# A change to a kernel

A Trainium2 kernel in raw Bass. Each change is traced through the code before it is run; then its result is given, and at the end why.

## The inputs

From the reference program:

~~~python
kernel_name = 'mk_conv_preact_d1_conv_nhwc768_8fdda3'
_drawn_inputs = setup_inputs
def setup_inputs(seed: int = 0):
    np.random.seed(seed)
    _w = jnp.asarray
    def _rec_inputs():
        import jax
        import jax.numpy as jnp
        _gk = jax.random.key(seed)
        x = 7.572e-06 + 1 * jax.random.normal(jax.random.fold_in(_gk, 1), (64, 14, 14, 768), jnp.float32)
        return x
    x = _rec_inputs()
    def _L0_conv_setup():
        import jax, jax.numpy as jnp
        import numpy as np
        B, H, W = (64, 14, 14)
        DIM, NH, LORA = (768, 12, 4)
        HD = DIM // NH
        key = jax.random.key(seed)
        ks = jax.random.split(key, 12)
        s = 0.02
        return {'x': jax.random.normal(ks[0], (B, H, W, DIM), dtype=jnp.float32), 'qkv_w': jax.random.normal(ks[1], (3 * DIM, DIM), dtype=jnp.float32) * s, 'qkv_b': jax.random.normal(ks[2], (3 * DIM,), dtype=jnp.float32) * s, 'proj_w': jax.random.normal(ks[3], (DIM, DIM), dtype=jnp.float32) * s, 'proj_b': jax.random.normal(ks[4], (DIM,), dtype=jnp.float32) * s, 'la_q': jax.random.normal(ks[5], (LORA, DIM), dtype=jnp.float32) * s, 'lb_q': jax.random.normal(ks[6], (DIM, LORA), dtype=jnp.float32) * s, 'la_v': jax.random.normal(ks[7], (LORA, DIM), dtype=jnp.float32) * s, 'lb_v': jax.random.normal(ks[8], (DIM, LORA), dtype=jnp.float32) * s, 'rel_pos_h': jax.random.normal(ks[9], (2 * H - 1, HD), dtype=jnp.float32) * s, 'rel_pos_w': jax.random.normal(ks[10], (2 * W - 1, HD), dtype=jnp.float32) * s}
    _L0_conv_all = _L0_conv_setup()
    _L0_conv_in = {k: v for k, v in _L0_conv_all.items() if k in ('qkv_w', 'qkv_b', 'proj_w', 'proj_b', 'la_q', 'lb_q', 'la_v', 'lb_v', 'rel_pos_h', 'rel_pos_w', )}
    del _L0_conv_all
    return {
        "x": x,
        "L0_conv_qkv_w": _L0_conv_in["qkv_w"],
        "L0_conv_qkv_b": _L0_conv_in["qkv_b"],
        "L0_conv_proj_w": _L0_conv_in["proj_w"],
        "L0_conv_proj_b": _L0_conv_in["proj_b"],
        "L0_conv_la_q": _L0_conv_in["la_q"],
        "L0_conv_lb_q": _L0_conv_in["lb_q"],
        "L0_conv_la_v": _L0_conv_in["la_v"],
        "L0_conv_lb_v": _L0_conv_in["lb_v"],
        "L0_conv_rel_pos_h": _L0_conv_in["rel_pos_h"],
        "L0_conv_rel_pos_w": _L0_conv_in["rel_pos_w"],
    }
def setup_inputs(seed=0):
    import zlib
    import numpy as np
    out = dict(_drawn_inputs(seed))
    spreads = {}
    factors = {'L0_conv_qkv_b': 5.121,
     'L0_conv_proj_b': 2.778,
     'L0_conv_la_q': 8.0,
     'L0_conv_lb_q': 8.0,
     'L0_conv_la_v': 8.0,
     'L0_conv_lb_v': 8.0,
     'L0_conv_rel_pos_h': 8.0,
     'L0_conv_rel_pos_w': 8.0}
    for name, (base, spread) in spreads.items():
        noise = np.random.default_rng([zlib.crc32(name.encode()), seed]).standard_normal(out[name].shape)
        drawn = base * np.exp(spread * noise) if base else spread * noise
        out[name] = jnp.asarray(drawn.astype(out[name].dtype))
    for name, factor in factors.items():
        out[name] = (out[name] * factor).astype(out[name].dtype)
    return out
~~~

## The kernel

This version passes the check below. Parts that the changes do not touch are left out, as marked.

~~~python
from contextlib import ExitStack
import concourse.bass as bass
from concourse import mybir
F32 = mybir.dt.float32
F16 = mybir.dt.float16
U32 = mybir.dt.uint32
ALU = mybir.AluOpType
ACT = mybir.ActivationFunctionType
AX = mybir.AxisListType
RMAX = bass.bass_isa.ReduceOp.max
B, H, W, C = 64, 14, 14, 768
NH, HD = 12, 64
LORA = 4
GROUPS = 32
EPS = 1e-5
PAIRS = B // 2
TOK = H * W
HALF = TOK // 2
NT = 2 * TOK
CT = C // 128
HP = NH // 2
GP = C // GROUPS // CT
SW = H * 2 * HP
RC = 3
RCH = (H + RC - 1) // RC
REL_ONE = 4096.0
REL_EXP = float(8.0 / REL_ONE)
SCALE = HD ** -0.5
PHASE1 = [("Q", 0, 0), ("S", 1, 5, 1), ("T", 1, 5, 0), ("N", 1, 5, 1), ("P", 1, 4, 1),
          ("Q", 0, 1), ("Q", 0, 2), ("P", 1, 5, 0), ("T", 1, 5, 1), ("Q", 0, 3), ("P", 1, 5, 1), ("Q", 0, 4),
          ("Q", 0, 5), ("Y", 1, 0), ("R", 0, 0), ("Y", 1, 1), ("Z", 1, 0), ("R", 0, 1),
          ("Y", 1, 2), ("Z", 1, 1), ("R", 0, 2), ("Y", 1, 3), ("Z", 1, 2), ("R", 0, 3), ("R", 0, 4),
          ("K", 0, 0), ("Z", 1, 3), ("Y", 1, 4), ("Y", 1, 5), ("Z", 1, 4),
          ("S", 0, 0, 0), ("N", 0, 0, 0), ("V", 0, 0), ("Z", 1, 5), ("VX", 0, 0)]
NEXT = {
# ... lines 36 to 54 left out
MIDDLE = PHASE1 + phase2("pe")
ACT_ORDER = PHASE1 + phase2("act")
DVE_ORDER = [PHASE1[1], PHASE1[0]] + PHASE1[2:] + phase2("dve")
RING_KINDS = ("Q", "K", "V", "VX", "R", "Y", "Z", "X", "G")
RING_STEPS = [s for s in MIDDLE if s[0] in RING_KINDS]
PER_PAIR = {"Q": 6, "K": 6, "V": 6, "VX": 6, "R": RCH, "Y": 6, "Z": 6, "X": 6, "G": 2}
def ring_bank(step):
    n = RING_STEPS.index(step)
    return (n + (n >= RING_STEPS.index(("Q", 0, 2))) + (n >= RING_STEPS.index(("Q", 0, 4)))) % 3
def ring_before(order, before, n):
    bank = ring_bank(order[n])
    for s in reversed(order[:n]):
        if s[0] in RING_KINDS and ring_bank(s) == bank:
            return s, 0
    for s in reversed(before):
        if s[0] in RING_KINDS and ring_bank(s) == bank:
            return s, 1
    return None, 0
class Turn:
    def __init__(self, q, par, half):
        self.q, self.par, self.half = q, par, half
    def of(self, old):
        if old == 0:
            return self
        if self.par == 0:
            return Turn(self.q - old, 1, self.half - (1 if old == 1 else 0))
        return Turn(self.q - old, 0, self.half + (1 if old == -1 else 0))
def wait(eng, sem, per, q, k):
    if isinstance(q, int):
        if per * q + k > 0:
            eng.wait_ge(sem, per * q + k)
    else:
        eng.wait_ge(sem, q * per + k)
def walk(eng, steps, middle, loop_pairs):
    first = [s for s in middle if s[1] != 1]
    last = [s for s in middle if s[1] != -1]
    lead = [s for s in middle if s[1] == -1]
    tail = [s for s in middle if s[1] == 1]
    steps("lead", lead, [], Turn(-1, 1, -1))
    steps("first", first, lead, Turn(0, 0, 0))
# ... lines 95 to 98 left out
    steps("last", last, middle, Turn(n, n % 2, n // 2))
    steps("tail", tail, last, Turn(n + 1, (n + 1) % 2, (n + 1) // 2))
def build(nc, x, qkv_w, qkv_b, proj_w, proj_b, la_q, lb_q, la_v, lb_v, rel_h, rel_w, out, pairs=PAIRS):
    V, A, T, G = nc.vector, nc.scalar, nc.tensor, nc.gpsimd
    with ExitStack() as keep:
        def sb(stack, name, shape, dt):
            return stack.enter_context(nc.sbuf_tensor(name, shape, dt))
        w_hi = sb(keep, "w_hi", [128, CT, 4 * C], F16)
        w_lo = sb(keep, "w_lo", [128, CT, 4 * C], F16)
        rt_hi = sb(keep, "rt_hi", [128, 2, H, 64], F16)
        rt_lo = sb(keep, "rt_lo", [128, 2, H, 64], F16)
        k_one = sb(keep, "k_one", [128, 2, 2, NT], F16)
        k_two = sb(keep, "k_two", [128, 2, 2, NT], F16)
        ident = sb(keep, "ident", [128, 128], F32)
# ... lines 113 to 115 left out
        inv = sb(keep, "inv", [128, 5], F32)
        exp_scale = sb(keep, "exp_scale", [128, 1], F32)
        neg_scale = sb(keep, "neg_scale", [128, 1], F32)
        rel_scale = sb(keep, "rel_scale", [128, 1], F32)
        rel_hi_scale = sb(keep, "rel_hi_scale", [128, 1], F32)
        y_scale = sb(keep, "y_scale", [128, 1], F32)
        x_sb = sb(keep, "x_sb", [HALF, 2, 4, C], F32)
        x_in = [keep.enter_context(nc.semaphore(f"x_in{i}")) for i in range(2)]
        x_rows = x.rearrange("(n b) h w c -> (n b h w) c", b=2).rearrange("(n t p) c -> n p t c", t=4, p=HALF)
        prepare(nc, locals())
        attend(nc, locals(), pairs)
    return nc
def prepare(nc, g):
    V, A, T, G, sb = g["V"], g["A"], g["T"], g["G"], g["sb"]
    w_hi, w_lo, rt_hi, rt_lo, k_one = g["w_hi"], g["w_lo"], g["rt_hi"], g["rt_lo"], g["k_one"]
    ident, gmean, bias, pw, inv = g["ident"], g["gmean"], g["bias"], g["pw"], g["inv"]
    NR = 2 * H - 1
    with ExitStack() as own:
        stage = sb(own, "stage", [128, 24, C], F32)
        la = sb(own, "la", [LORA, 2, C], F32)
        lbT = sb(own, "lbT", [LORA, 2, C], F32)
        rel = sb(own, "rel", [NR, 2, 2, HD], F32)
        pick = sb(own, "pick", [NR, H, H], F32)
        rel16 = sb(own, "rel16", [128, 2, 2, TOK], F16)
        onehot = sb(own, "onehot", [128, TOK], F16)
        mx = sb(own, "mx", [128, 5], F32)
        bmx = sb(own, "bmx", [128, 4], F32)
        tile_mx = sb(own, "tile_mx", [128, 2 * CT], F32)
        top = sb(own, "top", [128, 5], F32)
        expo = sb(own, "expo", [128, 5], U32)
        tmp = sb(own, "tmp", [128, 1], F32)
        mask = sb(own, "mask", [128, 1], F32)
        ring = own.enter_context(nc.psum_tensor("prep_ring", [128, 4, 512], F32))
        lora_ps = own.enter_context(nc.psum_tensor("lora_ps", [128, 4, 512], F32))
        sem = lambda name: own.enter_context(nc.semaphore(name))
# ... lines 151 to 153 left out
        pool_step, consts_made, maxima, reduced, scaled = (
            sem("pool_step"), sem("consts_made"), sem("maxima"), sem("reduced"), sem("scaled"))
        dve_step = sem("dve_step")
        turned, hi_made, lo_made = sem("turned"), sem("hi_made"), sem("lo_made")
        rel_ps_done, rel_hi_made, rel_lo_made = sem("rel_ps_done"), sem("rel_hi_made"), sem("rel_lo_made")
# ... lines 159 to 162 left out
        def _(sp):
            sp.dma_start(la[:, 0, :], g["la_q"]).then_inc(lora_in, 16)
            sp.dma_start(la[:, 1, :], g["la_v"]).then_inc(lora_in, 16)
            sp.dma_start(lbT[:, 0, :], g["lb_q"].rearrange("c r -> r c"),
                         allow_slow_non_contiguous=True).then_inc(lora_in, 16)
            sp.dma_start(lbT[:, 1, :], g["lb_v"].rearrange("c r -> r c"),
                         allow_slow_non_contiguous=True).then_inc(lora_in, 16)
            for i, src in ((0, g["qkv_w"][0:C]), (1, g["qkv_w"][C:2 * C]), (3, g["proj_w"]),
                           (2, g["qkv_w"][2 * C:3 * C])):
                sp.dma_start(stage[:, CT * i:CT * i + CT, :],
                             src.rearrange("(j p) c -> p j c", p=128)).then_inc(w_in[i], 16)
            sp.dma_start(g["x_sb"][:, 0], g["x_rows"][0]).then_inc(g["x_in"][0], 16)
        @block.scalar
        def _(act):
            act.dma_start(bias[:, 0:18], g["qkv_b"].rearrange("(j p) -> p j", p=128),
                          allow_slow_non_contiguous=True).then_inc(small_in, 16)
            act.dma_start(bias[:, 18:24], g["proj_b"].rearrange("(j p) -> p j", p=128),
                          allow_slow_non_contiguous=True).then_inc(small_in, 16)
            for copy in range(2):
                act.dma_start(rel[:, 0, copy, :], g["rel_h"]).then_inc(small_in, 16)
                act.dma_start(rel[:, 1, copy, :], g["rel_w"]).then_inc(small_in, 16)
            act.wait_ge(scaled, 1)
            for n, (grp, t, j0) in enumerate(turns):
                act.wait_ge(turned, n + 1)
                A.activation(w_hi[:, t, 128 * j0:128 * j0 + 384], ring[:, n % 4, 0:384], ACT.Copy,
                             scale=inv[:, grp:grp + 1]).then_inc(hi_made, 1)
            act.wait_ge(rel_ps_done, 1)
            for ax in range(2):
                A.activation(rel16[:, 0, ax, :], lora_ps[:, ax, 0:TOK], ACT.Copy,
                             scale=inv[:, 4:5]).then_inc(rel_hi_made, 1)
        @block.gpsimd
        def _(pool):
            count = [0]
            def step(ins):
                count[0] += 1
                ins.then_inc(pool_step, 1)
                pool.wait_ge(pool_step, count[0])
            step(G.memset(ident[:, :], 0.0))
            step(G.affine_select(out=ident[:, :], in_=ident[:, :], compare_op=ALU.not_equal, fill=1.0, base=0,
                                 pattern=[[-1, 128]], channel_multiplier=1))
            step(G.memset(gmean[:, :], 1.0 / GP))
            view = gmean[:, :].rearrange("p (a b) -> p a b", b=GP)
            step(G.affine_select(out=view, in_=view, compare_op=ALU.is_ge, fill=0.0, base=0,
                                 pattern=[[-GP, 128 // GP], [0, GP]], channel_multiplier=1))
            step(G.affine_select(out=view, in_=view, compare_op=ALU.is_ge, fill=0.0, base=GP - 1,
                                 pattern=[[GP, 128 // GP], [0, GP]], channel_multiplier=-1))
            step(G.memset(pick[:, :, :], 0.0))
            step(G.affine_select(out=pick[:, :, :], in_=pick[:, :, :], compare_op=ALU.not_equal, fill=1.0,
                                 base=1 - H, pattern=[[-1, H], [1, H]], channel_multiplier=1))
            step(G.memset(onehot[:, :], 0.0))
            for quad in range(4):
                view = onehot[:, :].rearrange("p (h w) -> p h w", h=H)
                pattern = [[-1, H], [0, W]] if quad % 2 == 0 else [[0, H], [-1, W]]
                for part in range(2):
                    step(G.affine_select(out=view, in_=view, compare_op=ALU.not_equal, fill=REL_ONE,
                                         base=-(32 * quad + 16 * part), pattern=pattern, channel_multiplier=1))
            step(G.memset(mask[:, :], 0.0))
            for at in range(16, 128, 16):
                step(G.affine_select(out=mask[:, :], in_=mask[:, :], compare_op=ALU.is_ge,
                                     fill=float(at // 16 % 2), base=at - 1, pattern=[[0, 1]],
                                     channel_multiplier=-1))
            G.memset(mx[:, :], 0.0).then_inc(consts_made, 1)
            pool.wait_ge(maxima, 1)
            G.partition_all_reduce(top[:, :], mx[:, :], 128, RMAX).then_inc(reduced, 1)
            pool.wait_ge(reduced, 1)
            for slot in range(2):
                for image in range(2):
                    keys = slice(TOK * image, TOK * image + TOK)
                    step(G.tensor_copy(k_one[64:128, slot, 0, keys], onehot[64:128, :]))
                    step(G.tensor_copy(k_one[0:64, slot, 1, keys], onehot[0:64, :]))
        @block.vector
        def _(dve):
            count = [0]
            def step(ins):
                count[0] += 1
                ins.then_inc(dve_step, 1)
                dve.wait_ge(dve_step, count[0])
            V.memset(expo[:, :], 0x7F800000)
            V.memset(rt_hi[:, :, :, :], 0.0)
            step(V.memset(rt_lo[:, :, :, :], 0.0))
            dve.wait_ge(consts_made, 1)
            def maximum(i):
                V.tensor_reduce(mx[:, i:i + 1], stage[:, CT * i:CT * i + CT, :], AX.XY, ALU.max,
                                apply_absolute_value=True)
# ... lines 247 to 277 left out
            step(V.scalar_tensor_tensor(g["exp_scale"][:, :], pw[:, 0:1], SCALE, pw[:, 1:2], ALU.mult, ALU.mult))
            step(V.tensor_scalar(g["neg_scale"][:, :], g["exp_scale"][:, :], -1.0, None, ALU.mult))
            step(V.scalar_tensor_tensor(g["rel_scale"][:, :], pw[:, 4:5], REL_EXP, inv[:, 1:2], ALU.mult, ALU.mult))
            step(V.tensor_tensor(g["rel_hi_scale"][:, :], g["rel_scale"][:, :], mask[:, :], ALU.mult))
            step(V.tensor_tensor(g["y_scale"][:, :], pw[:, 3:4], pw[:, 2:3], ALU.mult))
            V.tensor_copy(tmp[:, :], pw[:, 0:1]).then_inc(scaled, 1)
            for n, (grp, t, j0) in enumerate(turns):
                dve.wait_ge(hi_made, n + 1)
                V.scalar_tensor_tensor(w_lo[:, t, 128 * j0:128 * j0 + 384], ring[:, n % 4, 0:384],
                                       inv[:, grp:grp + 1], w_hi[:, t, 128 * j0:128 * j0 + 384],
                                       ALU.mult, ALU.subtract).then_inc(lo_made, 1)
            for ax in range(2):
                dve.wait_ge(rel_hi_made, ax + 1)
                V.scalar_tensor_tensor(rel16[:, 1, ax, :], lora_ps[:, ax, 0:TOK], inv[:, 4:5],
                                       rel16[:, 0, ax, :], ALU.mult, ALU.subtract).then_inc(rel_lo_made, 1)
            dve.wait_ge(rel_lo_made, 2)
            for part, table in enumerate((rt_hi, rt_lo)):
                for head in range(2):
                    for at in (32 * head, 32 * head + 16):
                        rows = slice(64 * head, 64 * head + 64)
                        V.tensor_copy(table[rows, :, :, at:at + H],
                                      rel16[rows, part, :, :].rearrange("p a (r k) -> p a r k", r=H))
        @block.tensor
        def _(pe):
            pe.wait_ge(lora_in, 16 * 4)
            for n, j in enumerate(lora_tiles):
                if n >= 2:
                    pe.wait_ge(merged, n - 1)
                which, jj = n // CT, n % CT
                for half in range(2):
                    last = T.matmul(lora_ps[:, 2 * (n % 2) + half, 0:384],
                                    lbT[:, which, 128 * jj:128 * jj + 128],
                                    la[:, which, 384 * half:384 * half + 384], start=True, stop=True)
                last.then_inc(lora_done, 1)
            pe.wait_ge(merged, 12)
            pe.wait_ge(small_in, 16 * 6)
            pe.wait_ge(pool_step, 7)
            for ax in range(2):
                last = T.matmul(lora_ps[:, ax, 0:TOK], rel[:, ax, :, :].rearrange("r c d -> r (c d)"),
                                pick[:, :, :].rearrange("r a b -> r (a b)"), start=True, stop=True)
            last.then_inc(rel_ps_done, 1)
            pe.wait_ge(w_in[1], 16)
            pe.wait_ge(w_in[3], 16)
            for n, (grp, t, j0) in enumerate(turns):
                if n >= 4:
                    pe.wait_ge(lo_made, n - 3)
                for i in range(3):
                    if grp < 3:
                        src = stage[:, j0 + i, :].rearrange("p (a b) -> p b a", b=CT)[:, t, :]
                    else:
                        src = stage[:, j0 + i, 128 * t:128 * t + 128]
                    last = T.transpose(ring[:, n % 4, 128 * i:128 * i + 128], src, ident[:, :])
                last.then_inc(turned, 1)
def attend(nc, g, pairs):
    V, A, T, G, sb = g["V"], g["A"], g["T"], g["G"], g["sb"]
    w_hi, w_lo, rt_hi, rt_lo = g["w_hi"], g["w_lo"], g["rt_hi"], g["rt_lo"]
    k_one, k_two = g["k_one"], g["k_two"]
    ident, gmean, bias = g["ident"], g["gmean"], g["bias"]
    exp_scale, neg_scale, rel_scale, rel_hi_scale, y_scale = (
        g["exp_scale"], g["neg_scale"], g["rel_scale"], g["rel_hi_scale"], g["y_scale"])
    x_sb, x_in, x_rows = g["x_sb"], g["x_in"], g["x_rows"]
    out_rows = g["out"].rearrange("(n b) h w c -> (n b h w) c", b=2).rearrange("(n t p) c -> n p t c", t=4, p=HALF)
    with ExitStack() as own:
        S = lambda name, shape, dt: sb(own, name, shape, dt)
        sem = lambda name: own.enter_context(nc.semaphore(name))
        xT = S("xT", [128, CT, NT], F32)
        xn_hi = S("xn_hi", [128, 2, CT, NT], F16)
        xn_lo = S("xn_lo", [128, 2, CT, NT], F16)
        q_one = S("q_one", [128, 2, HP, NT], F16)
        q_two = S("q_two", [128, 2, HP, NT], F16)
        rel_sb = S("rel_sb", [128, HP, NT], F16)
        rel_part = S("rel_part", [128, 2, RC * SW], F16)
        vT = S("vT", [128, 2, NT], F32)
        v_hi = S("v_hi", [HALF, 2, 4, 128], F16)
        v_lo = S("v_lo", [HALF, 2, 4, 128], F16)
# ... lines 353 to 367 left out
        var_eps = S("var_eps", [128, 2], F32)
        rstd = S("rstd", [128, 2], F32)
        minus_half = S("minus_half", [128, 2], F32)
        ring = own.enter_context(nc.psum_tensor("ring", [128, 3, 512], F32))
        score = own.enter_context(nc.psum_tensor("score", [128, 2, 512], F32))
        pT = own.enter_context(nc.psum_tensor("pT", [128, 2, 512], F32))
        o_ps = own.enter_context(nc.psum_tensor("o_ps", [128, 512], F32))
        y_out = [sem("y_out0"), sem("y_out1")]
        q_copied, rel_copied, k_copied = sem("q_copied"), sem("rel_copied"), sem("k_copied")
        y_sb_free = sem("y_sb_free")
        done = {k: sem(f"done_{k}") for k in RING_KINDS}
        read = {k: sem(f"read_{k}") for k in RING_KINDS}
        hi_made = {k: sem(f"hi_made_{k}") for k in ("Q", "K", "VX", "R")}
# ... lines 381 to 390 left out
        def _(sp):
            def load(turn):
                q = turn.q
                if not (isinstance(q, int) and q < 2):
                    wait(sp, read["Z"], 6, q - 2, 6)
                sp.dma_start(x_sb[:, turn.par], x_rows[q]).then_inc(x_in[turn.par], 16)
            def store(turn, m):
                wait(sp, read["Z"], 6, turn.q, m + 1)
                sp.dma_start(out_rows[turn.q][:, :, 128 * m:128 * m + 128],
                             y_sb[:, m % 2]).then_inc(y_out[m % 2], 16)
            def copy_q_hi(turn):
                wait(sp, hi_made["Q"], 6, turn.q, 6)
                sp.dma_start(q_two[64:128, 0], q_one[0:64, 0]).then_inc(q_copied, 16)
                sp.dma_start(q_two[0:64, 1], q_one[64:128, 1]).then_inc(q_copied, 16)
            def copy_rel(turn):
                wait(sp, read["R"], RCH, turn.q, RCH)
                for head in range(2):
                    for ax in range(2):
                        at = 64 * (1 - head) + 32 * ax
                        sp.dma_start(q_one[at:at + 32, head],
                                     rel_sb[64 * ax + 32 * head:64 * ax + 32 * head + 32]).then_inc(rel_copied, 16)
            def copy_k_hi(turn, k):
                wait(sp, hi_made["K"], 6, turn.q, k + 1)
                for head in range(2):
                    rows = slice(64 * head, 64 * head + 64)
                    sp.dma_start(k_two[rows, k % 2, head], k_one[rows, k % 2, head]).then_inc(k_copied, 16)
            def steps(phase, order, before, turn):
                if phase not in ("lead", "tail"):
                    copy_q_hi(turn)
                if phase not in ("lead", "first"):
                    for m in range(3):
                        store(turn.of(1), m)
                if phase not in ("lead", "tail"):
                    copy_rel(turn)
                    copy_k_hi(turn, 0)
                if phase not in ("lead", "first"):
                    for m in range(3, 6):
                        store(turn.of(1), m)
                if phase not in ("lead", "last", "tail"):
                    load(turn.of(-1))
                if phase not in ("lead", "tail"):
                    if phase != "first":
                        for slot in range(2):
                            wait(sp, y_out[slot], 48, turn.q, 0)
                    sp.sem_inc(y_sb_free, 1)
                    for k in range(1, HP):
                        copy_k_hi(turn, k)
            walk(sp, steps, MIDDLE, pairs - 2)
            for slot in range(2):
                sp.wait_ge(y_out[slot], 16 * 3 * pairs)
        @block.tensor
        def _(pe):
            def steps(phase, order, before, turn):
                for n, step in enumerate(order):
# ... lines 445 to 461 left out
                    elif kind == "VX":
                        wait(pe, read["V"], 6, t.q, k + 1)
                        for i in range(4):
                            last = T.transpose(ring[0:HALF, bank, 128 * i:128 * i + 128],
                                               vT[:, k % 2, HALF * i:HALF * i + HALF], ident[:, :])
                        last.then_inc(done[kind], 1)
                    elif kind == "R":
                        if k == 0:
                            wait(pe, read["Q"], 6, t.q, 6)
                        T.matmul(ring[:, bank, 0:2], w_hi[:, 0, 0:128], w_hi[:, 0, 0:2], start=True, stop=True)
                        for i, row in enumerate(range(RC * k, min(RC * k + RC, H))):
                            for part, (tab, qq) in enumerate(((rt_hi, q_one), (rt_hi, q_two), (rt_lo, q_one))):
                                for ax in range(2):
                                    for head in range(2):
                                        rows = slice(64 * head, 64 * head + 64)
                                        to = slice(64 * ax + 32 * head, 64 * ax + 32 * head + 32)
                                        grid = qq[rows, head].rearrange("p a (b h w) -> p (a b) h w", b=2, h=H)
                                        mov = grid[:, :, row, :] if ax == 0 else grid[:, :, :, row]
                                        last = T.matmul(ring[to, bank, SW * i:SW * i + SW],
                                                        tab[rows, ax, row, 32 * head:32 * head + 32], mov,
                                                        start=(part == 0), stop=(part == 2))
                        last.then_inc(done[kind], 1)
                    elif kind == "S":
                        unit = 2 * k + step[3]
                        if unit == 0:
                            wait(pe, q_copied, 32, t.q, 32)
                            wait(pe, rel_copied, 64, t.q, 64)
                        wait(pe, read["K"], 6, t.q, k + 1)
                        wait(pe, k_copied, 192, t.q, 32 * k + 32)
                        wait(pe, exps_done, 12, t.q, unit)
                        c0 = TOK * step[3]
# ... lines 493 to 556 left out
        def _(act):
            def steps(phase, order, before, turn):
                for step in order:
# ... lines 560 to 573 left out
                    elif kind == "VX":
                        wait(act, done[kind], 6, t.q, k + 1)
                        if not (phase == "first" and k < 2):
                            wait(act, pv_done, 12, t.q, 2 * k - 2)
                        A.activation(v_hi[:, k % 2].rearrange("p a b -> p (a b)"), ring[0:HALF, bank, :],
                                     ACT.Copy).then_inc(hi_made[kind], 1)
                    elif kind == "R":
                        wait(act, done[kind], RCH, t.q, k + 1)
                        wait(act, read["R"], RCH, t.q, max(k - 1, 0))
                        n = SW * min(RC, H - RC * k)
                        A.activation(rel_part[:, k % 2, 0:n], ring[:, bank, 0:n], ACT.Copy,
                                     scale=rel_hi_scale[:, :]).then_inc(hi_made[kind], 1)
                    elif kind == "N":
                        unit = 2 * k + step[3]
                        wait(act, neg_max_made, 12, t.q, unit + 1)
                        for i in range(4):
                            head, half = i // 2, i % 2
# ... lines 591 to 623 left out
        def _(pool):
            def steps(phase, order, before, turn):
                for step in order:
                    if step[0] == "G" and step[2] == 1:
                        t = turn.of(step[1])
                        wait(pool, read["G"], 2, t.q, 2)
                        G.tensor_tensor(rstd[:, :], var_eps[:, :], minus_half[:, :], ALU.pow).then_inc(rstd_made, 1)
                    elif step[0] == "H":
                        t = turn.of(step[1])
                        wait(pool, xn_hi_made, 3, t.q, step[2] + 1)
                        two = slice(2 * step[2], 2 * step[2] + 2)
                        G.tensor_tensor(xn_lo[:, t.par, two], xT[:, two, :], xn_hi[:, t.par, two],
                                        ALU.subtract).then_inc(xn_lo_made, 1)
            G.memset(minus_half[:, :], -0.5).then_inc(minus_half_made, 1)
            pool.wait_ge(minus_half_made, 1)
            walk(pool, steps, ACT_ORDER, pairs - 2)
        @block.vector
        def _(dve):
            def steps(phase, order, before, turn):
                for n, step in enumerate(order):
# ... lines 644 to 659 left out
                    elif kind == "VX":
                        wait(dve, hi_made[kind], 6, t.q, k + 1)
                        V.tensor_tensor(v_lo[:, k % 2].rearrange("p a b -> p (a b)"), ring[0:HALF, bank, :],
                                        v_hi[:, k % 2].rearrange("p a b -> p (a b)"),
                                        ALU.subtract).then_inc(read[kind], 1)
                    elif kind == "R":
                        wait(dve, hi_made[kind], RCH, t.q, k + 1)
                        n_rows = min(RC, H - RC * k)
                        for ax in range(2):
                            rows = slice(64 * ax, 64 * ax + 64)
                            grid = rel_sb[rows, :, :].rearrange("p a (b h w) -> p (a b) h w", b=2, h=H)
                            for i in range(n_rows):
                                line = RC * k + i
                                to = grid[:, :, line, :] if ax == 0 else grid[:, :, :, line]
                                cols = slice(SW * i, SW * i + SW)
                                last = V.scalar_tensor_tensor(
                                    to, ring[rows, bank, cols].rearrange("p (g w) -> p g w", w=W),
                                    rel_scale[rows, :],
                                    rel_part[rows, k % 2, cols].rearrange("p (g w) -> p g w", w=W),
                                    ALU.mult, ALU.subtract)
                        last.then_inc(read[kind], 1)
                    elif kind == "S":
                        unit = 2 * k + step[3]
# ... lines 683 to 727 left out
                        V.tensor_copy(mean[:, :], ring[:, bank, 0:2]).then_inc(read["G"], 1)
# ... lines 729 to 736 left out
                        V.tensor_scalar(var_eps[:, :], ring[:, bank, 0:2], EPS, None, ALU.add).then_inc(read["G"], 1)
# ... lines 738 to 746 left out
_INS = ["x", "L0_conv_qkv_w", "L0_conv_qkv_b", "L0_conv_proj_w", "L0_conv_proj_b", "L0_conv_la_q",
        "L0_conv_lb_q", "L0_conv_la_v", "L0_conv_lb_v", "L0_conv_rel_pos_h", "L0_conv_rel_pos_w"]
def kernel(**inputs):
# ... lines 750 to 754 left out
    for name in _INS:
        a = np.ascontiguousarray(inputs[name])
        arrays[f"in_{name}"] = a
        args.append(nc.dram_tensor(f"in_{name}", a.shape, mybir.dt.from_np(a.dtype), kind="ExternalInput").ap())
    args.append(nc.dram_tensor("out_0", (B, H, W, C), F32, kind="ExternalOutput").ap())
# ... lines 760 to 763 left out
~~~

## The check

Each version is built for the chip and then run in the instruction-level simulator with its race detector on. The run must end, and the outputs must be finite and agree with the reference within bounds. A version can fail by a data race, a semaphore race, a deadlock, NaN or inf, wrong values, a read of memory that it has not written, or a refusal by the build. The simulator fills memory that was never written with NaN and refuses most reads of bytes that still belong to an earlier tile.

## Change 1, to the kernel above

~~~diff
--- before.py
+++ after.py
@@ -21,15 +21,15 @@
 HP = NH // 2
 GP = C // GROUPS // CT
 SW = H * 2 * HP
-RC = 3
-RCH = (H + RC - 1) // RC
+NR = 2 * H - 1
+ROW = H * SW
 REL_ONE = 4096.0
 REL_EXP = float(8.0 / REL_ONE)
 SCALE = HD ** -0.5
 PHASE1 = [("Q", 0, 0), ("S", 1, 5, 1), ("T", 1, 5, 0), ("N", 1, 5, 1), ("P", 1, 4, 1),
-          ("Q", 0, 1), ("Q", 0, 2), ("P", 1, 5, 0), ("T", 1, 5, 1), ("Q", 0, 3), ("P", 1, 5, 1), ("Q", 0, 4),
-          ("Q", 0, 5), ("Y", 1, 0), ("R", 0, 0), ("Y", 1, 1), ("Z", 1, 0), ("R", 0, 1),
-          ("Y", 1, 2), ("Z", 1, 1), ("R", 0, 2), ("Y", 1, 3), ("Z", 1, 2), ("R", 0, 3), ("R", 0, 4),
+          ("Q", 0, 1), ("Q", 0, 2), ("P", 1, 5, 0), ("T", 1, 5, 1), ("R", 0, 0), ("Q", 0, 3), ("P", 1, 5, 1),
+          ("R", 0, 1), ("Q", 0, 4), ("R", 0, 2), ("Q", 0, 5), ("R", 0, 3), ("Y", 1, 0), ("R", 0, 4),
+          ("Y", 1, 1), ("R", 0, 5), ("Z", 1, 0), ("Y", 1, 2), ("Z", 1, 1), ("Y", 1, 3), ("Z", 1, 2),
           ("K", 0, 0), ("Z", 1, 3), ("Y", 1, 4), ("Y", 1, 5), ("Z", 1, 4),
           ("S", 0, 0, 0), ("N", 0, 0, 0), ("V", 0, 0), ("Z", 1, 5), ("VX", 0, 0)]
 NEXT = {
@@ -57,10 +57,10 @@
 DVE_ORDER = [PHASE1[1], PHASE1[0]] + PHASE1[2:] + phase2("dve")
 RING_KINDS = ("Q", "K", "V", "VX", "R", "Y", "Z", "X", "G")
 RING_STEPS = [s for s in MIDDLE if s[0] in RING_KINDS]
-PER_PAIR = {"Q": 6, "K": 6, "V": 6, "VX": 6, "R": RCH, "Y": 6, "Z": 6, "X": 6, "G": 2}
+PER_PAIR = {"Q": 6, "K": 6, "V": 6, "VX": 6, "R": 6, "Y": 6, "Z": 6, "X": 6, "G": 2}
 def ring_bank(step):
     n = RING_STEPS.index(step)
-    return (n + (n >= RING_STEPS.index(("Q", 0, 2))) + (n >= RING_STEPS.index(("Q", 0, 4)))) % 3
+    return (n + (n >= RING_STEPS.index(("Q", 0, 2)))) % 3
 def ring_before(order, before, n):
     bank = ring_bank(order[n])
     for s in reversed(order[:n]):
@@ -105,8 +105,8 @@
             return stack.enter_context(nc.sbuf_tensor(name, shape, dt))
         w_hi = sb(keep, "w_hi", [128, CT, 4 * C], F16)
         w_lo = sb(keep, "w_lo", [128, CT, 4 * C], F16)
-        rt_hi = sb(keep, "rt_hi", [128, 2, H, 64], F16)
-        rt_lo = sb(keep, "rt_lo", [128, 2, H, 64], F16)
+        rt_hi = sb(keep, "rt_hi", [128, 2, 32], F16)
+        rt_lo = sb(keep, "rt_lo", [128, 2, 32], F16)
         k_one = sb(keep, "k_one", [128, 2, 2, NT], F16)
         k_two = sb(keep, "k_two", [128, 2, 2, NT], F16)
         ident = sb(keep, "ident", [128, 128], F32)
@@ -117,10 +117,10 @@
         exp_scale = sb(keep, "exp_scale", [128, 1], F32)
         neg_scale = sb(keep, "neg_scale", [128, 1], F32)
         rel_scale = sb(keep, "rel_scale", [128, 1], F32)
-        rel_hi_scale = sb(keep, "rel_hi_scale", [128, 1], F32)
         y_scale = sb(keep, "y_scale", [128, 1], F32)
         x_sb = sb(keep, "x_sb", [HALF, 2, 4, C], F32)
         x_in = [keep.enter_context(nc.semaphore(f"x_in{i}")) for i in range(2)]
+        rel_dram = nc.dram_tensor("rel_scratch", (2, 128, ROW), F16, kind="Internal").ap()
         x_rows = x.rearrange("(n b) h w c -> (n b h w) c", b=2).rearrange("(n t p) c -> n p t c", t=4, p=HALF)
         prepare(nc, locals())
         attend(nc, locals(), pairs)
@@ -129,14 +129,11 @@
     V, A, T, G, sb = g["V"], g["A"], g["T"], g["G"], g["sb"]
     w_hi, w_lo, rt_hi, rt_lo, k_one = g["w_hi"], g["w_lo"], g["rt_hi"], g["rt_lo"], g["k_one"]
     ident, gmean, bias, pw, inv = g["ident"], g["gmean"], g["bias"], g["pw"], g["inv"]
-    NR = 2 * H - 1
     with ExitStack() as own:
         stage = sb(own, "stage", [128, 24, C], F32)
         la = sb(own, "la", [LORA, 2, C], F32)
         lbT = sb(own, "lbT", [LORA, 2, C], F32)
         rel = sb(own, "rel", [NR, 2, 2, HD], F32)
-        pick = sb(own, "pick", [NR, H, H], F32)
-        rel16 = sb(own, "rel16", [128, 2, 2, TOK], F16)
         onehot = sb(own, "onehot", [128, TOK], F16)
         mx = sb(own, "mx", [128, 5], F32)
         bmx = sb(own, "bmx", [128, 4], F32)
@@ -144,7 +141,6 @@
         top = sb(own, "top", [128, 5], F32)
         expo = sb(own, "expo", [128, 5], U32)
         tmp = sb(own, "tmp", [128, 1], F32)
-        mask = sb(own, "mask", [128, 1], F32)
         ring = own.enter_context(nc.psum_tensor("prep_ring", [128, 4, 512], F32))
         lora_ps = own.enter_context(nc.psum_tensor("lora_ps", [128, 4, 512], F32))
         sem = lambda name: own.enter_context(nc.semaphore(name))
@@ -188,7 +184,7 @@
                              scale=inv[:, grp:grp + 1]).then_inc(hi_made, 1)
             act.wait_ge(rel_ps_done, 1)
             for ax in range(2):
-                A.activation(rel16[:, 0, ax, :], lora_ps[:, ax, 0:TOK], ACT.Copy,
+                A.activation(rt_hi[:, ax, 0:NR], lora_ps[:, ax, 0:NR], ACT.Copy,
                              scale=inv[:, 4:5]).then_inc(rel_hi_made, 1)
         @block.gpsimd
         def _(pool):
@@ -206,21 +202,13 @@
                                  pattern=[[-GP, 128 // GP], [0, GP]], channel_multiplier=1))
             step(G.affine_select(out=view, in_=view, compare_op=ALU.is_ge, fill=0.0, base=GP - 1,
                                  pattern=[[GP, 128 // GP], [0, GP]], channel_multiplier=-1))
-            step(G.memset(pick[:, :, :], 0.0))
-            step(G.affine_select(out=pick[:, :, :], in_=pick[:, :, :], compare_op=ALU.not_equal, fill=1.0,
-                                 base=1 - H, pattern=[[-1, H], [1, H]], channel_multiplier=1))
             step(G.memset(onehot[:, :], 0.0))
             for quad in range(4):
                 view = onehot[:, :].rearrange("p (h w) -> p h w", h=H)
-                pattern = [[-1, H], [0, W]] if quad % 2 == 0 else [[0, H], [-1, W]]
+                pattern = [[1, H], [0, W]] if quad % 2 == 0 else [[0, H], [1, W]]
                 for part in range(2):
                     step(G.affine_select(out=view, in_=view, compare_op=ALU.not_equal, fill=REL_ONE,
-                                         base=-(32 * quad + 16 * part), pattern=pattern, channel_multiplier=1))
-            step(G.memset(mask[:, :], 0.0))
-            for at in range(16, 128, 16):
-                step(G.affine_select(out=mask[:, :], in_=mask[:, :], compare_op=ALU.is_ge,
-                                     fill=float(at // 16 % 2), base=at - 1, pattern=[[0, 1]],
-                                     channel_multiplier=-1))
+                                         base=1 - H - (32 * quad + 16 * part), pattern=pattern, channel_multiplier=1))
             G.memset(mx[:, :], 0.0).then_inc(consts_made, 1)
             pool.wait_ge(maxima, 1)
             G.partition_all_reduce(top[:, :], mx[:, :], 128, RMAX).then_inc(reduced, 1)
@@ -238,8 +226,8 @@
                 ins.then_inc(dve_step, 1)
                 dve.wait_ge(dve_step, count[0])
             V.memset(expo[:, :], 0x7F800000)
-            V.memset(rt_hi[:, :, :, :], 0.0)
-            step(V.memset(rt_lo[:, :, :, :], 0.0))
+            V.memset(rt_hi[:, :, :], 0.0)
+            step(V.memset(rt_lo[:, :, :], 0.0))
             dve.wait_ge(consts_made, 1)
             def maximum(i):
                 V.tensor_reduce(mx[:, i:i + 1], stage[:, CT * i:CT * i + CT, :], AX.XY, ALU.max,
@@ -278,7 +266,6 @@
             step(V.scalar_tensor_tensor(g["exp_scale"][:, :], pw[:, 0:1], SCALE, pw[:, 1:2], ALU.mult, ALU.mult))
             step(V.tensor_scalar(g["neg_scale"][:, :], g["exp_scale"][:, :], -1.0, None, ALU.mult))
             step(V.scalar_tensor_tensor(g["rel_scale"][:, :], pw[:, 4:5], REL_EXP, inv[:, 1:2], ALU.mult, ALU.mult))
-            step(V.tensor_tensor(g["rel_hi_scale"][:, :], g["rel_scale"][:, :], mask[:, :], ALU.mult))
             step(V.tensor_tensor(g["y_scale"][:, :], pw[:, 3:4], pw[:, 2:3], ALU.mult))
             V.tensor_copy(tmp[:, :], pw[:, 0:1]).then_inc(scaled, 1)
             for n, (grp, t, j0) in enumerate(turns):
@@ -288,15 +275,9 @@
                                        ALU.mult, ALU.subtract).then_inc(lo_made, 1)
             for ax in range(2):
                 dve.wait_ge(rel_hi_made, ax + 1)
-                V.scalar_tensor_tensor(rel16[:, 1, ax, :], lora_ps[:, ax, 0:TOK], inv[:, 4:5],
-                                       rel16[:, 0, ax, :], ALU.mult, ALU.subtract).then_inc(rel_lo_made, 1)
+                V.scalar_tensor_tensor(rt_lo[:, ax, 0:NR], lora_ps[:, ax, 0:NR], inv[:, 4:5],
+                                       rt_hi[:, ax, 0:NR], ALU.mult, ALU.subtract).then_inc(rel_lo_made, 1)
             dve.wait_ge(rel_lo_made, 2)
-            for part, table in enumerate((rt_hi, rt_lo)):
-                for head in range(2):
-                    for at in (32 * head, 32 * head + 16):
-                        rows = slice(64 * head, 64 * head + 64)
-                        V.tensor_copy(table[rows, :, :, at:at + H],
-                                      rel16[rows, part, :, :].rearrange("p a (r k) -> p a r k", r=H))
         @block.tensor
         def _(pe):
             pe.wait_ge(lora_in, 16 * 4)
@@ -311,10 +292,10 @@
                 last.then_inc(lora_done, 1)
             pe.wait_ge(merged, 12)
             pe.wait_ge(small_in, 16 * 6)
-            pe.wait_ge(pool_step, 7)
+            pe.wait_ge(pool_step, 2)
             for ax in range(2):
-                last = T.matmul(lora_ps[:, ax, 0:TOK], rel[:, ax, :, :].rearrange("r c d -> r (c d)"),
-                                pick[:, :, :].rearrange("r a b -> r (a b)"), start=True, stop=True)
+                last = T.matmul(lora_ps[:, ax, 0:NR], rel[:, ax, :, :].rearrange("r c d -> r (c d)"),
+                                ident[0:NR, 0:NR], start=True, stop=True)
             last.then_inc(rel_ps_done, 1)
             pe.wait_ge(w_in[1], 16)
             pe.wait_ge(w_in[3], 16)
@@ -333,8 +314,8 @@
     w_hi, w_lo, rt_hi, rt_lo = g["w_hi"], g["w_lo"], g["rt_hi"], g["rt_lo"]
     k_one, k_two = g["k_one"], g["k_two"]
     ident, gmean, bias = g["ident"], g["gmean"], g["bias"]
-    exp_scale, neg_scale, rel_scale, rel_hi_scale, y_scale = (
-        g["exp_scale"], g["neg_scale"], g["rel_scale"], g["rel_hi_scale"], g["y_scale"])
+    exp_scale, neg_scale, rel_scale, y_scale = g["exp_scale"], g["neg_scale"], g["rel_scale"], g["y_scale"]
+    rel_dram = g["rel_dram"]
     x_sb, x_in, x_rows = g["x_sb"], g["x_in"], g["x_rows"]
     out_rows = g["out"].rearrange("(n b) h w c -> (n b h w) c", b=2).rearrange("(n t p) c -> n p t c", t=4, p=HALF)
     with ExitStack() as own:
@@ -345,8 +326,8 @@
         xn_lo = S("xn_lo", [128, 2, CT, NT], F16)
         q_one = S("q_one", [128, 2, HP, NT], F16)
         q_two = S("q_two", [128, 2, HP, NT], F16)
-        rel_sb = S("rel_sb", [128, HP, NT], F16)
-        rel_part = S("rel_part", [128, 2, RC * SW], F16)
+        rel_t = S("rel_t", [128, 2, H, SW], F16)
+        rel_rows = S("rel_rows", [128, H, SW], F16)
         vT = S("vT", [128, 2, NT], F32)
         v_hi = S("v_hi", [HALF, 2, 4, 128], F16)
         v_lo = S("v_lo", [HALF, 2, 4, 128], F16)
@@ -368,12 +349,20 @@
         var_eps = S("var_eps", [128, 2], F32)
         rstd = S("rstd", [128, 2], F32)
         minus_half = S("minus_half", [128, 2], F32)
+        rel_turn = S("rel_turn", [128, 2], F32)
         ring = own.enter_context(nc.psum_tensor("ring", [128, 3, 512], F32))
         score = own.enter_context(nc.psum_tensor("score", [128, 2, 512], F32))
         pT = own.enter_context(nc.psum_tensor("pT", [128, 2, 512], F32))
         o_ps = own.enter_context(nc.psum_tensor("o_ps", [128, 512], F32))
+        def rel_psum(bank, ax):
+            return ring[64 * ax:64 * ax + 64, bank, 0:NT].rearrange("p (u v) -> p u v", v=2 * H if ax == 0 else W)
+        def rel_lines(part, ax, k):
+            to = "p a (g b) -> p g a b" if ax == 0 else "p a (g b) -> p g b a"
+            return rel_t[64 * ax:64 * ax + 64, part].rearrange(to, g=HP)[:, k]
         y_out = [sem("y_out0"), sem("y_out1")]
-        q_copied, rel_copied, k_copied = sem("q_copied"), sem("rel_copied"), sem("k_copied")
+        q_copied, k_copied = sem("q_copied"), sem("k_copied")
+        rel_saved, rel_shifted, rel_placed = sem("rel_saved"), sem("rel_shifted"), sem("rel_placed")
+        rel_rows_cleared = sem("rel_rows_cleared")
         y_sb_free = sem("y_sb_free")
         done = {k: sem(f"done_{k}") for k in RING_KINDS}
         read = {k: sem(f"read_{k}") for k in RING_KINDS}
@@ -402,13 +391,20 @@
                 wait(sp, hi_made["Q"], 6, turn.q, 6)
                 sp.dma_start(q_two[64:128, 0], q_one[0:64, 0]).then_inc(q_copied, 16)
                 sp.dma_start(q_two[0:64, 1], q_one[64:128, 1]).then_inc(q_copied, 16)
-            def copy_rel(turn):
-                wait(sp, read["R"], RCH, turn.q, RCH)
+            def save_rel(turn):
+                wait(sp, hi_made["R"], 6, turn.q, 6)
+                sp.dma_start(rel_dram[0], rel_t[:, 0].rearrange("p a b -> p (a b)")).then_inc(rel_saved, 16)
+                wait(sp, read["R"], 6, turn.q, 6)
+                sp.dma_start(rel_dram[1], rel_t[:, 1].rearrange("p a b -> p (a b)")).then_inc(rel_saved, 16)
+            def shift_rel(turn):
+                wait(sp, rel_saved, 32, turn.q, 32)
                 for head in range(2):
                     for ax in range(2):
-                        at = 64 * (1 - head) + 32 * ax
-                        sp.dma_start(q_one[at:at + 32, head],
-                                     rel_sb[64 * ax + 32 * head:64 * ax + 32 * head + 32]).then_inc(rel_copied, 16)
+                        for part in range(2):
+                            at = 64 * (1 - head) + 32 * ax + 16 * part
+                            start = (128 * part + 64 * ax + 32 * head) * ROW
+                            src = bass.AP(rel_dram.tensor, start, [[ROW, H], [ROW + SW, H], [1, SW]])
+                            sp.dma_start(rel_rows[at:at + H], src).then_inc(rel_shifted, 16)
             def copy_k_hi(turn, k):
                 wait(sp, hi_made["K"], 6, turn.q, k + 1)
                 for head in range(2):
@@ -416,12 +412,18 @@
                     sp.dma_start(k_two[rows, k % 2, head], k_one[rows, k % 2, head]).then_inc(k_copied, 16)
             def steps(phase, order, before, turn):
                 if phase not in ("lead", "tail"):
+                    if phase == "first":
+                        sp.wait_ge(rel_rows_cleared, 1)
                     copy_q_hi(turn)
+                    save_rel(turn)
                 if phase not in ("lead", "first"):
-                    for m in range(3):
+                    store(turn.of(1), 0)
+                if phase not in ("lead", "tail"):
+                    shift_rel(turn)
+                if phase not in ("lead", "first"):
+                    for m in range(1, 3):
                         store(turn.of(1), m)
                 if phase not in ("lead", "tail"):
-                    copy_rel(turn)
                     copy_k_hi(turn, 0)
                 if phase not in ("lead", "first"):
                     for m in range(3, 6):
@@ -466,26 +468,24 @@
                                                vT[:, k % 2, HALF * i:HALF * i + HALF], ident[:, :])
                         last.then_inc(done[kind], 1)
                     elif kind == "R":
-                        if k == 0:
-                            wait(pe, read["Q"], 6, t.q, 6)
+                        wait(pe, read["Q"], 6, t.q, k + 1)
                         T.matmul(ring[:, bank, 0:2], w_hi[:, 0, 0:128], w_hi[:, 0, 0:2], start=True, stop=True)
-                        for i, row in enumerate(range(RC * k, min(RC * k + RC, H))):
-                            for part, (tab, qq) in enumerate(((rt_hi, q_one), (rt_hi, q_two), (rt_lo, q_one))):
-                                for ax in range(2):
-                                    for head in range(2):
-                                        rows = slice(64 * head, 64 * head + 64)
-                                        to = slice(64 * ax + 32 * head, 64 * ax + 32 * head + 32)
-                                        grid = qq[rows, head].rearrange("p a (b h w) -> p (a b) h w", b=2, h=H)
-                                        mov = grid[:, :, row, :] if ax == 0 else grid[:, :, :, row]
-                                        last = T.matmul(ring[to, bank, SW * i:SW * i + SW],
-                                                        tab[rows, ax, row, 32 * head:32 * head + 32], mov,
-                                                        start=(part == 0), stop=(part == 2))
+                        for part, (tab, qq) in enumerate(((rt_hi, q_one), (rt_hi, q_two), (rt_lo, q_one))):
+                            for ax in range(2):
+                                for head in range(2):
+                                    rows = slice(64 * head, 64 * head + 64)
+                                    to = slice(64 * ax + 32 * head, 64 * ax + 32 * head + 32)
+                                    mov = qq[rows, head, k, :]
+                                    if ax == 0:
+                                        mov = mov.rearrange("p (i h w) -> p h i w", i=2, h=H)
+                                    last = T.matmul(ring[to, bank, 0:NT], tab[rows, ax, :], mov,
+                                                    start=(part == 0), stop=(part == 2))
                         last.then_inc(done[kind], 1)
                     elif kind == "S":
                         unit = 2 * k + step[3]
                         if unit == 0:
                             wait(pe, q_copied, 32, t.q, 32)
-                            wait(pe, rel_copied, 64, t.q, 64)
+                            wait(pe, rel_placed, 4, t.q, 4)
                         wait(pe, read["K"], 6, t.q, k + 1)
                         wait(pe, k_copied, 192, t.q, 32 * k + 32)
                         wait(pe, exps_done, 12, t.q, unit)
@@ -578,11 +578,13 @@
                         A.activation(v_hi[:, k % 2].rearrange("p a b -> p (a b)"), ring[0:HALF, bank, :],
                                      ACT.Copy).then_inc(hi_made[kind], 1)
                     elif kind == "R":
-                        wait(act, done[kind], RCH, t.q, k + 1)
-                        wait(act, read["R"], RCH, t.q, max(k - 1, 0))
-                        n = SW * min(RC, H - RC * k)
-                        A.activation(rel_part[:, k % 2, 0:n], ring[:, bank, 0:n], ACT.Copy,
-                                     scale=rel_hi_scale[:, :]).then_inc(hi_made[kind], 1)
+                        wait(act, done[kind], 6, t.q, k + 1)
+                        if k == 0:
+                            wait(act, rel_saved, 32, t.q, 0)
+                        for ax in range(2):
+                            last = A.activation(rel_lines(0, ax, k), rel_psum(bank, ax), ACT.Copy,
+                                                scale=rel_scale[64 * ax:64 * ax + 64, :])
+                        last.then_inc(hi_made[kind], 1)
                     elif kind == "N":
                         unit = 2 * k + step[3]
                         wait(act, neg_max_made, 12, t.q, unit + 1)
@@ -634,6 +636,18 @@
                         two = slice(2 * step[2], 2 * step[2] + 2)
                         G.tensor_tensor(xn_lo[:, t.par, two], xT[:, two, :], xn_hi[:, t.par, two],
                                         ALU.subtract).then_inc(xn_lo_made, 1)
+                    elif step[0] == "R" and step[2] == HP - 1:
+                        t = turn.of(step[1])
+                        wait(pool, rel_shifted, 128, t.q, 128)
+                        G.tensor_tensor(rel_turn[0:32, :], minus_half[0:32, :], minus_half[0:32, :], ALU.mult)
+                        for head in range(2):
+                            for ax in range(2):
+                                at = 64 * (1 - head) + 32 * ax
+                                to = "p g (i h w) -> p h (g i) w" if ax == 0 else "p g (i h w) -> p w (g i) h"
+                                G.tensor_copy(q_one[at:at + 32, head].rearrange(to, i=2, h=H),
+                                              rel_rows[at:at + 32].rearrange("p a (g b) -> p a g b", b=H)
+                                              ).then_inc(rel_placed, 1)
+            G.memset(rel_rows[:, :, :], 0.0).then_inc(rel_rows_cleared, 1)
             G.memset(minus_half[:, :], -0.5).then_inc(minus_half_made, 1)
             pool.wait_ge(minus_half_made, 1)
             walk(pool, steps, ACT_ORDER, pairs - 2)
@@ -663,20 +677,11 @@
                                         v_hi[:, k % 2].rearrange("p a b -> p (a b)"),
                                         ALU.subtract).then_inc(read[kind], 1)
                     elif kind == "R":
-                        wait(dve, hi_made[kind], RCH, t.q, k + 1)
-                        n_rows = min(RC, H - RC * k)
+                        wait(dve, hi_made[kind], 6, t.q, k + 1)
                         for ax in range(2):
-                            rows = slice(64 * ax, 64 * ax + 64)
-                            grid = rel_sb[rows, :, :].rearrange("p a (b h w) -> p (a b) h w", b=2, h=H)
-                            for i in range(n_rows):
-                                line = RC * k + i
-                                to = grid[:, :, line, :] if ax == 0 else grid[:, :, :, line]
-                                cols = slice(SW * i, SW * i + SW)
-                                last = V.scalar_tensor_tensor(
-                                    to, ring[rows, bank, cols].rearrange("p (g w) -> p g w", w=W),
-                                    rel_scale[rows, :],
-                                    rel_part[rows, k % 2, cols].rearrange("p (g w) -> p g w", w=W),
-                                    ALU.mult, ALU.subtract)
+                            last = V.scalar_tensor_tensor(rel_lines(1, ax, k), rel_psum(bank, ax),
+                                                          rel_scale[64 * ax:64 * ax + 64, :], rel_lines(0, ax, k),
+                                                          ALU.mult, ALU.subtract)
                         last.then_inc(read[kind], 1)
                     elif kind == "S":
                         unit = 2 * k + step[3]
~~~

### Trace

1. Hunks in order.
 - Constants: `RC`, `RCH` go; `NR`, `ROW` = 14·168 = 2352 arrive. R becomes six steps, spread through `PHASE1`.
 - `PER_PAIR["R"]` = 6; `ring_bank` loses one jump.
 - `rt_hi`/`rt_lo` shrink to [128,2,32]; `rel_hi_scale` goes; DRAM `rel_scratch` (2,128,2352) F16 arrives.
 - `prepare`: `pick`, `rel16`, `mask` go; `onehot` is reversed; the table matmul uses `ident`; `pool_step` wait 7→2.
 - `attend`: `rel_sb`, `rel_part` become `rel_t`, `rel_rows`; `rel_turn` and two view helpers are added. `rel_copied` gives way to `rel_saved`, `rel_shifted`, `rel_placed`, `rel_rows_cleared`.
 - SP: `save_rel`, `shift_rel`, a split of the stores.
 - PE, ACT and DVE R bodies are rewritten; Pool gains an R branch and a memset.

2. Ring banks. New order: Q0 n=0 bank 0; Q1 bank 1; Q2 n=2 → 3%3 = 0; R0 bank 1; Q3 bank 2; R1 bank 0; Q4 bank 1; R2 bank 2; Q5 bank 0; R3 bank 1; Y0 bank 2; R4 bank 0; Y1 bank 1; R5 bank 2; Z0 bank 0. The total is 50 steps, last n=49 → 50%3 = 2. Before it was 49 steps, 48+2 = 50 → 2. Phase-two banks are therefore the old ones: one more step, one fewer jump. Each bank's previous user stands earlier in the shared order (R0 after Q1, R5 after Y0). The PE wait using `ring_before` is left out.

3. Tables. The matmul gives `rel` transposed, 27 columns, on 128 partitions (two copies of 64). `ident` is complete after Pool steps 1 and 2, so `pool_step` 2 is the right count. ACT writes `rt_hi[:, ax, 0:NR]` over a DVE memset: is that ordered? ACT first waits `scaled`, incremented by a much later DVE instruction; the Trainium skill's vector engine queue is strict FIFO, and DVE also waited on `dve_step` after that memset. The `rt_lo` write follows its own memset through `step`. Columns 27..31 remain zero. DVE reads `rt_hi` after `rel_hi_made`. The old copy loop goes, and nothing waited on it.

4. Index meaning. The new select fills where p + h − 13 − 32·quad − 16·part = 0, so local row p' = 13 − key. The wanted table index is h − key + 13 = h + p'. The DMA source is `[[ROW, H], [ROW + SW, H], [1, SW]]`: DRAM row p'+h, columns from SW·h. First: row 0, column 0. Last: p'=13, h=13 gives row 26, below 32, columns 13·168..2351. In bounds and the right value. `start` adds 128·part + 64·ax + 32·head rows, which matches the PSUM rows `64 * ax + 32 * head`.

5. Layout through the R step, ax 0. `mov` is reordered to (h, i, w), 392 columns. `rel_psum` views [64,14,28]; `rel_lines` views `p g a b` at k: [64,14,28]. So `rel_t[h, 28g+14i+w]`. Ax 1: columns (i,h,w), view [64,28,14]; `rel_lines` gives [64,28,14] with a = w. Both agree. Output 392 fp32 fits one bank. The four accumulation groups write partitions 0, 32, 64, 96, four distinct quadrants, so `start` in one does not clear another's bits under the Trainium skill's PSUM page zero region rule.

6. Placement. `q_one[at:at+32, head]` as `p h (g i) w` is [32,14,12,14]; g stride 392 = 2·196, so (g i) merges. `rel_rows` as `p a g b`, b=14, is [32,14,12,14], with g' = 2g+i. Ax 1 uses `p w (g i) h` against lines by w. Values match. Rows 14 and 15 of each 16 are never written by DMA: NaN? `G.memset(rel_rows[:, :, :], 0.0)` writes them, and SP waits `rel_rows_cleared` in the first phase before any shift. Pool's wait on `minus_half_made`, from a later Pool instruction, stands before its reads. Each Pool core reads only its own partitions, so the cross-core warning does not bite.

7. Hi and lo. Part 0 = f16(psum·scale); part 1 = psum·scale − part 0. The old mask produced the same pair in rows 0..13 and 16..29. Both new parts land in those rows, against the same `REL_ONE` keys.

8. PE now waits `read["Q"]` at 6q+k+1 for tile k only. It reads `q_one[rows, head, k]` and `q_two[rows, head, k]`; DVE's read of Q k follows ACT's hi. The Q body is left out, but each ring step has one `read` increment, and the matmul touches only tile k. `copy_q_hi` writes `q_two[64:128, 0]` and `[0:64, 1]`; R reads the opposite halves. No overlap.

9. `rel_t` reuse. ACT R0 of pair q waits `rel_saved` 32q. Pair 1: 32, the total of both saves of pair 0; no later save has been issued, so no partial increment of another DMA can fill it. DVE's write of part 1 follows `hi_made`. The second save itself waited `read["R"]` 6q+6, so old DVE reads of part 0 are ordered too.

10. DRAM and `rel_rows` reuse. Could save of pair 1 overwrite DRAM that shifts of pair 0 still read? Pool waits `rel_shifted` 128 = 8 DMAs·16, then four copies raise `rel_placed` to 4; PE S of pair 0 waits for 4; R of pair 1 follows on PE in program order; SP waits for its `hi_made`. So the save comes after both the shifts and Pool's reads of `rel_rows`. Middle pair q=5: wait 768, placed 24, same chain. Within a pair, shift waits `rel_saved` 32q+32, all landed, as the Trainium skill's DMA page demands for a dependent DMA.

11. `q_one` rel rows against S of the previous pair: ("S", 1, 5, 1) precedes every R on PE, and matmuls complete in order. R5 done → read R 6 → save → shift → Pool. Ordered.

12. Waiting cycle? Pool at R5 waits on SP's shift; SP first needs store 0, thus Z(1,0), which comes after R5 on PE but needs no `rel_placed`. The Z(1,2) buffer needs store 0 only; Z(1,3) needs store 1, issued after shift, and shift needs only saves. S(0,0,0) comes later than all of these. Pool's G and H for this phase belong to parts left out (phase2); `PHASE1` contains none, so Pool blocking there holds back nothing printed. No cycle appears.

13. New operands. Pool touches only SBUF. `rel_turn` reads `minus_half`, written and waited for. DVE takes one PSUM input and one SBUF input; the bases agree at 64·ax. Space: attend grows 9408+4704−4704−2016+8 = 7400 bytes, keep shrinks 6912+4; net about 484. The total has left-out lines, so it cannot be formed.

14. Weighing. No printed access lacks an order, and shapes, values and counts agree. The riskiest new access is the DRAM round trip with reuse of `rel_dram`, closed by `wait(pe, rel_placed, 4, t.q, 4)` ahead of the next pair's R. Residual risk sits in left-out phase2, the Q body and total space. The forecast is a pass.

Verdict before the run: it passes the check (chance of passing: 83 in 100).

### Result

The version passed the check.

## Why change 1 passed

A near version failed with a data race:

~~~text
RaceCondition: Serialization hazard (Pool instruction with Q7 core 4 reading SBUF partitions 64-79 then Pool instruction with Q7 core 0 reading SBUF partitions 64-79): the earlier instruction is Pool instruction #38 and engine Pool is only synchronized with Pool instructions through #37 when the current instruction issues; two Q7 cores both reading, or both writing, the same 16 SBUF partitions at the same time can corrupt data and hang the Pool engine (seen on trn2 hardware). Make the Pool engine wait for the earlier instruction's completion before it issues the current one.
Earlier instruction:
[cut]
~~~

From that version to this one:

~~~diff
--- before.py
+++ after.py
@@ -640,5 +640,5 @@
                         t = turn.of(step[1])
                         wait(pool, rel_shifted, 128, t.q, 128)
-                        G.tensor_tensor(rel_turn[:, :], minus_half[:, :], minus_half[:, :], ALU.mult)
+                        G.tensor_tensor(rel_turn[0:32, :], minus_half[0:32, :], minus_half[0:32, :], ALU.mult)
                         for head in range(2):
                             for ax in range(2):
~~~

The easiest break is on Pool. The first placement copy has head 0 and ax 0, so `at` = 64 and its operands cover partitions 64 to 95. The message states the deciding rule: two Q7 cores both reading, or both writing, the same 16 partitions need a completion wait between their instructions. Cores are counted from the operand's start, so core 0 of that copy reads 64-79.

Directly before it stands the `rel_turn` product, with no completion wait between. In the near version it took `minus_half[:, :]`, all 128 partitions, and its core 4 reads 64-79. That matches the message: core 4, then core 0. Instruction #38 is not printed in text, but the product is the only line that differs, and narrowing it removed the fault, so #38 is the product.

With `minus_half[0:32, :]` only cores 0 and 1 have a share, on 0-15 and 16-31. The four copies start at 64, 96, 0 and 32, 32 partitions each. Core 0 takes 64-79, 96-111, 0-15, 32-47; core 1 takes the 16 above each. No block of 16 passes to a different core, so no wait is needed among these five. The message puts Pool in step through #37, which covers the earlier wide instructions at that point. A run of either version on a chip: not run.

The trace in hindsight. No step reached the deciding place. Step 6 is false: "Each Pool core reads only its own partitions, so the cross-core warning does not bite". Core 0 reads 64-79 in the first copy, where a 128-partition Pool operand gives that block to core 4. Step 13 checked memory for Pool but not the start partitions of the new product and copies.

The other numbers recount: banks with total 50, last DRAM row 26, 768 and 24 at q = 5, 7400 and 484 bytes. Steps 2, 8, 12 and 13 lean partly on left-out lines (the PE wait that uses `ring_before`, the Q body, phase2, the space total). The pass settles, for the simulator, their doubts on ring waits, a cycle and space.

To carry over. When a change adds Pool compute instructions on partition slices that do not start at 0, map Q7 cores from each operand's start and compare with the neighbouring Pool instructions; where a different core reads, or writes, the same 16 partitions, look for a completion wait between them.
